# A change to a kernel

A Trainium2 kernel in raw Bass. Each change is traced through the code before it is run; then its result is given, and at the end why.

## The inputs

From the reference program:

~~~python
kernel_name = 'mk_gnn_resnorm_d4_gnn_r32_e98fc3'
~~~

The reference program's inputs, by name, type and shape:

~~~text
x: float32 [50000, 128]
src: int32 [25000]
dst: int32 [25000]
edge_weight: float32 [25000]
L0_gnn_Wm: float32 [257, 128]
L0_gnn_bm: float32 [128]
L0_gnn_W1: float32 [256, 128]
L0_gnn_b1: float32 [128]
L0_gnn_W2: float32 [128, 128]
L0_gnn_b2: float32 [128]
L1_gnn_W_src: float32 [3, 128, 128]
L1_gnn_W_dst: float32 [3, 128, 128]
L1_gnn_att: float32 [3, 128]
L1_gnn_bias: float32 [3, 128]
L2_gnn_weight: float32 [128, 256]
L2_gnn_bias: float32 [128]
L3_gnn_W1: float32 [128, 128]
L3_gnn_as1: float32 [4, 32]
L3_gnn_ad1: float32 [4, 32]
L3_gnn_b1: float32 [128]
L3_gnn_W2: float32 [128, 128]
L3_gnn_as2: float32 [4, 32]
L3_gnn_ad2: float32 [4, 32]
L3_gnn_b2: float32 [128]
L3_gnn_W3: float32 [128, 512]
L3_gnn_as3: float32 [4, 128]
L3_gnn_ad3: float32 [4, 128]
L3_gnn_b3: float32 [128]
~~~

## The kernel

This version passes the check below. Parts that the changes do not touch are left out, as marked.

~~~python
import concourse.bass as bass
from concourse import mybir
from contextlib import ExitStack
F32 = mybir.dt.float32
I32 = mybir.dt.int32
U8 = mybir.dt.uint8
BF16 = mybir.dt.bfloat16
ALU = mybir.AluOpType
ACT = mybir.ActivationFunctionType
P = 128
N, E = 50000, 25000
CH = 512
TILES = CH // P
DL, EL = 4, 5
NCH = -(-N // (CH * DL)) * DL
ECH = -(-E // (CH * EL)) * EL
NP, EP = NCH * CH, ECH * CH
DIT, EIT = NCH // DL, ECH // EL
NT = EP // P
RP = NT // 2
TAB = NP + EP
HEADS = 4
PARTS = 3
EPS = 1e-5
SLOPE = 0.2
FAR = float(1 << 20)
# ... lines 27 to 33 stand in the diff
        self.sem = sem
    def done(self, n):
        return n + (CREDIT + 1)
class Pass:
    def __init__(self, sems, index, per_round):
        self.sems, self.index, self.per_round = sems, index, per_round
    def wait(self, eng, it, lane):
        eng.wait_ge(self.sems[lane], it * self.per_round + (self.per_round + self.index + 1))
# ... lines 42 to 57 stand in the diff
        time = lane * DENSE_ROUND // DL
        for eng, name, takes in DENSE_STEPS:
            if eng == engine:
                steps.append((time % DENSE_ROUND, time // DENSE_ROUND, lane, name))
            time += int(takes)
    return sorted(steps, key=lambda step: step[0])
def build(nc, a, out, dbg):
    ctx = ExitStack()
    with ctx:
# ... lines 67 to 71 left out
            kind = "ExternalOutput" if name in dbg else "Internal"
            return nc.dram_tensor(name, shape, dt, kind=kind).ap()
        node_row = dram("node_row", [NP, 1], I32)
        table = [None] + [dram(f"table{i}", [TAB, P]) for i in range(1, 8)]
        own = {0: dram("own0", [EP, P]), 1: dram("own1", [EP, P]), 5: dram("own5", [EP, P])}
        staged = dram("staged", [EP, P])
        scores = dram("scores", [2 * HEADS, EP])
        work = sb("work", [P, EP + 4 * EL * CH])
        state = work[:, 0:EP]
        def lane_buffers(at, lanes):
            return [work[:, at + l * CH:at + (l + 1) * CH] for l in range(lanes)]
        G, H, A, B = [lane_buffers(EP + i * EL * CH, EL) for i in range(4)]
        names = "z f0 f1 y x1 xs0 xs1 xs2 x4 x5 p5 p6 x7 xo".split()
        d = {nm: lane_buffers(i * DL * CH, DL) for i, nm in enumerate(names)}
        assert len(names) * DL * CH <= EP + 4 * EL * CH
        def rows(buf):
            return buf.rearrange("p (j f) -> p j f", j=TILES)
        same = sb("same", [P, EP + 1], U8)
        ident = sb("ident", [P, P])
        one = sb("one", [1, 1])
        gather_row = sb("gather_row", [P, NT], I32)
        src_col = sb("src_col", [P, NT], I32)
        dst_col = sb("dst_col", [P, NT], I32)
        last_row = sb("last_row", [P, NT], I32)
        idx = [sb(f"idx{l}", [P, TILES], I32) for l in range(EL)]
        idx2 = [sb(f"idx2{l}", [P, TILES], I32) for l in range(EL)]
        shared = sb("shared", [P, EL * CH])
# ... lines 99 to 107 left out
        mats = {nm: sb(nm, [P, P]) for nm in
                "Wd0 Ws0 W1a W1b W2 Wz gS0 gS1 gS2 gD0 gD1 gD2 gB0 gB1 gB2 Wa Wx V1 V2 q0 q1 q2 q3 V3m".split()}
        c = {nm: sb("c_" + nm, [P, 1]) for nm in "bm b1 bz gb0 gb1 gb2 att0 att1 att2 natt0 natt1 natt2 vb1 vb2".split()}
        bc = {"gb2": sb("bc_gb2", [P, P])}
        bias3 = {nm: sb("bias_" + nm, [PARTS * 32, P], BF16) for nm in "b2 l2 b3".split()}
# ... lines 113 to 126 left out
        names_r = "cont contb contz contbz pre suf end".split()
# ... lines 128 to 131 left out
        def tmp(i):
            return work[0:RP, EP + i * 2 * P:EP + (i + 1) * 2 * P]
        T = {nm: tmp(i) for i, nm in enumerate("e s d f b t m w c u di dm".split())}
        bank = [ctx.enter_context(nc.psum_tensor(f"bank{i}", [P, CH], F32)) for i in range(8)]
        def stages(text):
            return {nm: Stage(sem(nm)) for nm in text.split()}
        all_stages = []
        def stage_set(prefix, text):
            got = {nm: Stage(sem(prefix + nm)) for nm in text.split()}
            all_stages.extend(got.values())
            return got
        D = {}
        for engine in ("tensor", "scalar", "vector", "sync"):
            names_ = [name for eng, name, _ in DENSE_STEPS if eng == engine]
            if engine == "sync":
                names_ = names_[:1]
            lane_sems_ = [sem(f"dense_{engine}{l}") for l in range(DL)]
            D.update({nm: Pass(lane_sems_, i, len(names_)) for i, nm in enumerate(names_)})
        LNS = stage_set("sn_", "st var sd rs out")
        E0 = stage_set("e_", "gT a hT s m neg scan h r last")
        GA = stage_set("g_", "idx pre a self b la lb e row stored")
        LA = stage_set("l_", "idx gT a e row stored")
        CA = stage_set("c_", "g h t v relu r rows state last stored")
        CM = stage_set("m_", "idx g t v c last")
        C3 = stage_set("h_", "g h sum t v carry z")
        TL = stage_set("t_", "o y xt x r g state idx")
        s_spread = sem("spread")
        s_phase = sem("phase")
        s_pool = sem("pool_settled")
        s_dve = sem("vector_settled")
        s_w = sem("weights")
# ... lines 163 to 168 left out
        s_z = lane_sems("z_loaded", DL)
        s_zo = lane_sems("dense_store", DL)
# ... lines 171 to 173 left out
        s_ga = lane_sems("gathered", EL)
# ... lines 175 to 200 left out
        def transpose4(src, dst, **kw):
            for j in range(TILES):
                ins = nc.tensor.transpose(dst[:, j * P:(j + 1) * P], src[:, j * P:(j + 1) * P], ident[:, :])
            return ins
        def rows4(src, mat, dst):
            for j in range(TILES):
                ins = nc.tensor.matmul(dst[:, j * P:(j + 1) * P], src[:, j * P:(j + 1) * P], mat[:, :],
                                       start=True, stop=True)
            return ins
        def bias_rows(nm, dst):
            four = bias3[nm][:, :].unsqueeze(1).to_broadcast([PARTS * 32, TILES, P])
            nc.tensor.matmul(dst.rearrange("p (j f) -> p j f", j=TILES), ones3[:, :], four, start=True, stop=False)
        def rows4_add(src, mat, dst, stop):
            for j in range(TILES):
                ins = nc.tensor.matmul(dst[:, j * P:(j + 1) * P], src[:, j * P:(j + 1) * P], mat[:, :],
                                       start=False, stop=stop and j == TILES - 1)
            return ins
# ... lines 218 to 223 left out
        brow = {nm: work[0:PARTS * 32, (19 + i) * P:(20 + i) * P] for i, nm in enumerate(("b2", "l2", "b3"))}
        bpart = work[0:PARTS * 32, 22 * P:22 * P + P // 2].bitcast(BF16)
        MB = EP // 10
# ... lines 227 to 235 left out
        loads = [(mats["Wd0"][:, :], a["L0_gnn_Wm"][0:P, :]), (mats["Ws0"][:, :], a["L0_gnn_Wm"][P:2 * P, :]),
                 (ww[:, :], a["L0_gnn_Wm"][2 * P:2 * P + 1, :]),
                 (mats["W1a"][:, :], a["L0_gnn_W1"][0:P, :]), (mats["W1b"][:, :], a["L0_gnn_W1"][P:2 * P, :]),
                 (mats["W2"][:, :], a["L0_gnn_W2"][:, :]),
                 (tmp_a, a["L2_gnn_weight"][:, 0:P]), (tmp_x, a["L2_gnn_weight"][:, P:2 * P]),
                 (mats["V1"][:, :], a["L3_gnn_W1"][:, :]), (mats["V2"][:, :], a["L3_gnn_W2"][:, :]),
# ... lines 242 to 244 left out
        for l in range(3):
            loads += [(mats[f"gS{l}"][:, :], a["L1_gnn_W_src"][l]), (mats[f"gD{l}"][:, :], a["L1_gnn_W_dst"][l]),
                      (c[f"gb{l}"][:, :], column(a["L1_gnn_bias"][l])), (c[f"att{l}"][:, :], column(a["L1_gnn_att"][l]))]
        loads.append((bc["gb2"][:, :], a["L1_gnn_bias"][2].partition_broadcast(P)))
        for nm, v in (("b2", a["L0_gnn_b2"]), ("l2", a["L2_gnn_bias"]), ("b3", a["L3_gnn_b3"])):
# ... lines 250 to 255 left out
        col_loads = [(src_col[:, :], a["src_col"]), (dst_col[:, :], a["dst_col"]), (nxt_col, a["nxt_col"]),
                     (compact_sb(dR), compact(a["dst_all"][1:1 + EP])), (compact_sb(pR), compact(a["dst_all"][0:EP])),
                     (compact_sb(nR), compact(a["dst_all"][2:2 + EP]))]
# ... lines 259 to 271 left out
        SETUP = "blk0 blk1 mats turned lin fused last node rowmask frow".split()
        def chain(eng, s):
            n = [0]
            def link(ins):
                n[0] += 1
                ins.then_inc(s, 1)
                eng.wait_ge(s, n[0])
            return link
        def setup_vector(dve):
# ... lines 281 to 287 left out
            for nm in ("t0", "f0", "y0", "stored"):
                for l in range(DL):
                    dve.sem_inc(D[nm].sems[l], D[nm].per_round)
            for l in range(DL):
                dve.sem_inc(s_zo[l], 16)
            link(v.memset(same[:, EP:EP + 1], 0))
# ... lines 294 to 304 left out
            link(v.tensor_scalar(last_row[:, :], tcol, FAR, None, ALU.add))
# ... lines 306 to 308 left out
            link(v.tensor_scalar(R["end"][:, :], R["contb"][:, :], -1.0, 1.0, ALU.mult, ALU.add))
# ... lines 310 to 324 left out
            for k in (1, 2, 3):
                link(v.tensor_copy(comb[k][:, 0:HEADS], asd[k][:, HEADS:]))
                link(v.tensor_tensor(comb[k][:, HEADS:], asd[k][:, 0:HEADS], asd[k][:, HEADS:], ALU.add))
            link(v.memset(ones3[:, :], 1.0))
            for nm in ("b2", "l2", "b3"):
# ... lines 330 to 334 left out
            for l in range(3):
                link(v.tensor_tensor(mats[f"gB{l}"][:, :], mats[f"gS{l}"][:, :], mats[f"gD{l}"][:, :], ALU.add))
                link(v.tensor_scalar(c[f"natt{l}"][:, :], c[f"att{l}"][:, :], -1.0, None, ALU.mult))
            for h in range(HEADS):
                link(v.tensor_scalar(mats[f"q{h}"][:, :], V3[:, h * P:(h + 1) * P], 1.0 / HEADS, None, ALU.mult))
            link(v.tensor_tensor(mats["V3m"][:, :], mats["q0"][:, :], mats["q1"][:, :], ALU.add))
            link(v.tensor_tensor(mats["V3m"][:, :], mats["V3m"][:, :], mats["q2"][:, :], ALU.add))
            link(v.tensor_tensor(mats["V3m"][:, :], mats["V3m"][:, :], mats["q3"][:, :], ALU.add))
# ... lines 343 to 346 left out
            link(v.tensor_copy(mats["Wa"][:, :], turned[:, 0:P]))
            link(v.tensor_copy(mats["Wx"][:, :], turned[:, P:2 * P]))
            v.tensor_copy(tcol[:, 0:1], tcol[:, 1:2]).then_inc(s_set, 1)
            dve.wait_ge(s_setp, 2)
            b3 = bank[3]
            link(v.tensor_tensor(mats["Wz"][:, :], b3[:, 0:P], mats["W1a"][:, :], ALU.add))
            link(v.tensor_tensor(c["bz"][:, :], b3[:, P:P + 1], c["b1"][:, :], ALU.add))
            for k in (1, 2):
                link(v.tensor_copy(dst8[k][:, :], b3[:, P + 8 * k:P + 8 * k + 8]))
            for h in range(HEADS):
                link(v.tensor_copy(src8[3][:, h:h + 1], b3[:, P + 32 + 2 * h:P + 33 + 2 * h]))
                link(v.tensor_copy(dst8[3][:, h:h + 1], b3[:, P + 33 + 2 * h:P + 34 + 2 * h]))
            link(v.tensor_tensor(dst8[3][:, HEADS:], src8[3][:, 0:HEADS], dst8[3][:, 0:HEADS], ALU.add))
# ... lines 360 to 366 left out
        def setup_tensor(pe):
# ... lines 368 to 370 left out
            sources = [tmp_a, tmp_x, mats["Wd0"][:, :], mats["V1"][:, :], mats["V2"][:, :]] + \
# ... lines 372 to 376 left out
            b3 = bank[3]
            def T_(i):
                return turned[:, i * P:(i + 1) * P]
            t.matmul(b3[:, 0:P], T_(2), mats["W1b"][:, :], start=True, stop=True)
            t.matmul(b3[:, P:P + 1], mats["W1b"][:, :], c["bm"][:, :], start=True, stop=True)
            for k in (1, 2):
                t.matmul(b3[:, P + 8 * k:P + 8 * k + 8], T_(2 + k), comb[k][:, :], start=True, stop=True)
            for h in range(HEADS):
                last = t.matmul(b3[:, P + 32 + 2 * h:P + 34 + 2 * h], T_(5 + h), asd[3][:, h::HEADS], start=True, stop=True)
# ... lines 386 to 456 left out
        def chunk_rows(tensor, it, lane):
            return tensor[bass.ds(it * (DL * CH) + lane * CH, CH), :].rearrange("(p j) f -> p (j f)", j=TILES)
        def dense_rounds(eng, engine, step):
            schedule = dense_schedule(engine)
            assert all(late <= 1 for _, late, _, _ in schedule)
# ... lines 462 to 470 left out
        def dense_sync(sp):
            rows_of = {"xs0": ("xs0", table[1]), "xs1": ("xs1", table[2]), "xs2": ("xs2", table[3]), "x4": ("out1", table[4]),
                       "p5": ("p5", table[5]), "p6": ("p6", table[6]), "x7": ("x7", table[7]), "xo": ("out3", out)}
            def step(name, it, l):
                if name == "stored":
                    sp.wait_ge(s_zo[l], it * (16 * 8) + 16)
                    sp.sem_inc(D["stored"].sems[l], 1)
                elif name == "z":
                    D["y0"].wait(sp, it, l)
                    settle(sp, s_sync)
                    D["t0"].wait(sp, it, l)
                    settle(sp, s_sync)
                    sp.dma_start(d["z"][l], chunk_rows(a["x"], it + 1, l)).then_inc(s_z[l], 16)
                else:
                    ready, target = rows_of[name]
                    D[ready].wait(sp, it, l)
                    settle(sp, s_sync)
                    sp.dma_start(chunk_rows(target, it, l), d[name][l]).then_inc(s_zo[l], 16)
            for l in range(DL):
                sp.dma_start(d["z"][l], chunk_rows(a["x"], 0, l)).then_inc(s_z[l], 16)
            dense_rounds(sp, "sync", step)
            for l in range(DL):
                sp.wait_ge(s_zo[l], DIT * 16 * 8 + 16)
                sp.wait_ge(s_z[l], (DIT + 1) * 16)
        def dense_tensor(pe):
            turns = {"t0": ("z", None), "t1": ("x1", "out0"), "t2": ("xs0", "xs0"), "t3": ("xs1", "xs1"), "t4": ("x4", "out1"),
                     "t5": ("x5", "out2"), "t6": ("p5", "p5"), "t7": ("p6", "p6"), "t8": ("f0", "f0e")}
            products = {"r0": ("f1", "f1", "W2", "b2"), "r1": ("f0", "f0b", "gS0", None), "r2": ("f1", "f1b", "gS1", None),
                        "r3": ("f0", "f0c", "gS2", None), "r4": ("f1", "f1c", "Wx", "l2"), "r5": ("f0", "f0d", "V1", None),
                        "r6": ("f1", "f1d", "V2", None), "r7": ("f0", "f0e", "V3m", "b3")}
            def step(name, it, l):
                if name == "m0":
                    D["f0"].wait(pe, it, l)
                    nc.tensor.matmul(bank[l][:, :], mats["W1a"][:, :], d["f0"][l], start=True, stop=True)\
                      .then_inc(D[name].sems[l], 1)
                elif name in turns:
                    buf, ready = turns[name]
                    if ready:
                        D[ready].wait(pe, it, l)
                    else:
                        pe.wait_ge(s_z[l], it * 16 + 16)
                        D["x7"].wait_before(pe, it, l)
                    transpose4(d[buf][l], bank[l]).then_inc(D[name].sems[l], 1)
                else:
                    buf, ready, mat, bias = products[name]
                    D[ready].wait(pe, it, l)
                    to = bank[DL + l] if name == "r7" else bank[l]
                    if bias:
                        bias_rows(bias, to)
                        rows4_add(d[buf][l], mats[mat], to, True).then_inc(D[name].sems[l], 1)
                    else:
                        rows4(d[buf][l], mats[mat], to).then_inc(D[name].sems[l], 1)
            dense_rounds(pe, "tensor", step)
        def dense_scalar(act):
            moves = {"f0": ("t0", "f0", None), "f1": ("m0", "f1", "b1"), "f0b": ("t1", "f0", None), "xs0": ("r1", "xs0", None),
                     "f1b": ("t2", "f1", "gb0"), "xs1": ("r2", "xs1", None), "f0c": ("t3", "f0", "gb1"),
                     "xs2": ("r3", "xs2", None), "f1c": ("t4", "f1", None), "f0d": ("t5", "f0", None), "p5": ("r5", "p5", None),
                     "f1d": ("t6", "f1", "vb1"), "p6": ("r6", "p6", None), "f0e": ("t7", "f0", "vb2"), "x7": ("t8", "x7", None)}
            def step(name, it, l):
                if name in moves:
                    ready, buf, bias = moves[name]
                    D[ready].wait(act, it, l)
                    if name == "xs0":
                        D["stored"].wait(act, it, l)
                    if bias:
                        ins = nc.scalar.activation(d[buf][l], bank[l][:, :], ACT.Relu, bias=c[bias][:, :])
                    else:
                        ins = nc.scalar.activation(d[buf][l], bank[l][:, :], ACT.Copy)
                else:
                    D["var" + name[2:]].wait(act, it, l)
                    ins = nc.scalar.activation(sd[:, l, :], mv[:, l, :, 1], ACT.Sqrt, bias=eps[:, :])
                ins.then_inc(D[name].sems[l], 1)
# ... lines 543 to 546 left out
        def norm_scalar(act, LN, lanes, n0):
            for l in range(lanes):
                act.wait_ge(LN["var"].sem, LN["var"].done(n0 + l))
                nc.scalar.activation(sd[:, l, :], mv[:, l, :, 1], ACT.Sqrt, bias=eps[:, :])\
                  .then_inc(LN["sd"].sem, 1)
        def norm_vector(dve, LN, lanes, n0, ready, ready_sem, src, dst):
            v = nc.vector
            for turn in range(lanes + 3):
                l = turn
                if l < lanes:
                    dve.wait_ge(ready_sem, ready(l))
# ... lines 558 to 574 left out
                    for j in range(TILES):
                        last = v.tensor_scalar(dst[l][:, j * P:(j + 1) * P], src[l][:, j * P:(j + 1) * P],
                                               mv[:, l, j, 0:1], rs[:, l, j:j + 1], ALU.subtract, ALU.mult)
                    last.then_inc(LN["out"].sem, 1)
        def over_rows(vec):
            return vec[:, :].unsqueeze(1).to_broadcast([P, TILES, P])
        def dense_vector(dve):
            v = nc.vector
            normed = ["x1", "x4", "x5", "xo"]
            def step(name, it, l):
                y = d["y"][l]
                if name in ("y0", "y2", "y3"):
                    ready, res, from_bank = {"y0": ("r0", "z", l), "y2": ("r4", "x4", l), "y3": ("r7", "x5", DL + l)}[name]
                    D[ready].wait(dve, it, l)
                    if name == "y0":
                        dve.wait_ge(s_z[l], it * 16 + 16)
                        D["out3"].wait_before(dve, it, l)
                    else:
                        D["out1" if name == "y2" else "out2"].wait(dve, it, l)
                    ins = v.tensor_tensor(y, bank[from_bank][:, :], d[res][l], ALU.add)
                elif name == "ya":
                    D["xs2"].wait(dve, it, l)
                    ins = v.tensor_tensor(rows(y), rows(d["xs2"][l]), over_rows(bc["gb2"]), ALU.add)
                elif name == "y1":
                    D["ya"].wait(dve, it, l)
                    ins = v.scalar_tensor_tensor(y, y, 0.0, d["x1"][l], ALU.max, ALU.add)
                elif name.startswith("st"):
                    D["y" + name[2:]].wait(dve, it, l)
                    for j in range(TILES):
                        ins = v.bn_stats(st[:, l, j, :], y[:, j * P:(j + 1) * P])
                elif name.startswith("var"):
                    D["st" + name[3:]].wait(dve, it, l)
                    settle(dve, s_settle)
                    for j in range(TILES):
                        ins = v.bn_aggr(mv[:, l, j, :], st[:, l, j, :])
                elif name.startswith("rs"):
                    D["sd" + name[2:]].wait(dve, it, l)
                    ins = v.reciprocal(rs[:, l, :], sd[:, l, :])
                else:
                    n = int(name[3:])
                    D[f"rs{n}"].wait(dve, it, l)
                    if n == 1:
                        D["stored"].wait(dve, it, l)
                    for j in range(TILES):
                        ins = v.tensor_scalar(d[normed[n]][l][:, j * P:(j + 1) * P], y[:, j * P:(j + 1) * P],
                                              mv[:, l, j, 0:1], rs[:, l, j:j + 1], ALU.subtract, ALU.mult)
                ins.then_inc(D[name].sems[l], 1)
            dense_rounds(dve, "vector", step)
        def gather4(pool, stage, cols, use, it, i2, par, source, free, into=None):
            for l in range(EL):
                n = num(use, it, l)
                for f, lag in free:
                    pool.wait_ge(f.sem, f.done(n - lag))
                    settle(pool, s_dsc)
                nc.gpsimd.tensor_copy(IDX[par][l][:, :], cols[:, bass.ds(it * (EL * TILES) + l * TILES, TILES)])\
                  .then_inc(stage.sem, 1)
                pool.wait_ge(stage.sem, stage.done(n))
                settle(pool, s_dsc)
                for j in range(TILES):
                    pool.indirect_dma_start(rows((into or GG)[par][l])[:, j, :], None, source,
                                            bass.IndirectOffsetOnAxis(ap=IDX[par][l][:, j:j + 1], axis=0))\
# ... lines 636 to 642 stand in the diff
        def spread_mask(e0):
            return same[:, bass.ds(e0 + 1, CH)]
        def put_state(dve, src, it, l, signal):
            e0 = at(it, l)
            nc.vector.scalar_tensor_tensor(state[:, bass.ds(e0, CH)], spread_mask(e0), 0.0, src,
                                           ALU.is_equal, ALU.mult).then_inc(signal.sem, 1)
        TAILS = [dict(bias="b2", res=own[0], base=0, keep=(own[1], 0), mat="gS0", to=table[1]),
                 dict(bias=None, res=own[1], base=0, keep=(table[4], NP), mat=None, to=None),
                 dict(bias="l2", res=table[4], base=NP, keep=(own[5], 0), mat="V1", to=table[5]),
                 dict(bias="b3", res=own[5], base=0, keep=None, mat=None, to=None)]
        MAT_USE = {0: 0, 2: 1}
# ... lines 654 to 673 stand in the diff
            sp.wait_ge(s_st[l], landed("store", phase, k, it) - 16 * dmas("store", phase, k))
            settle(sp, s_sync)
        def rows_out(eng, phase, it, l):
            eng.wait_ge(s_in2[l], landed("load_own", phase, 0, it))
        def stores_landed(sp, phase, k):
            for l in range(EL):
                sp.wait_ge(s_st[l], landed("store", phase, k, EIT - 1))
        def tail_vector(dve, k, it, into, feat, new):
            for l in range(EL):
# ... lines 683 to 689 left out
                nc.vector.tensor_tensor(into[l], bank[l][:, :], H[l], ALU.add).then_inc(TL["y"].sem, 1)
# ... lines 691 to 694 left out
        def tail_scalar(act, k, it, feat, rows_to):
            norm_scalar(act, LNS, EL, it * EL + k * ECH)
            for l in range(EL if k < 3 else 0):
                wait_chunk(act, TL["xt"], num(k, it, l))
                to = feat[l] if feat else state[:, bass.ds(at(it, l), CH)]
                nc.scalar.activation(to, bank[l][:, :], ACT.Copy).then_inc(TL["x"].sem, 1)
# ... lines 701 to 703 left out
        def tail_tensor(pe, k, it, feat, new):
# ... lines 705 to 707 left out
            for l in range(EL if k in MAT_USE else 0):
                wait_chunk(pe, TL["x"], num(k, it, l))
                rows4(feat[l], mats[TAILS[k]["mat"]], bank[l]).then_inc(TL["r"].sem, 1)
        def tail_sync(sp, k, it, new, rows_from):
# ... lines 712 to 717 left out
            for l in range(EL if k in MAT_USE else 0):
                wait_chunk(sp, TL["g"], num(MAT_USE[k], it, l))
                settle(sp, s_sync)
                sp.dma_start(slot_rows(tl["to"], at(it, l), NP), rows(rows_from[l])).then_inc(s_st[l], 16)
        TAIL_PHASE = [("first", 0), ("combine", 2), ("mean", 0), ("heads", 0)]
        def first_sync(sp, use):
# ... lines 724 to 731 left out
            def body(it, more):
                for l in range(EL):
                    rows_free(sp, "first", 0, it, l)
# ... lines 735 to 742 left out
            stores_landed(sp, "first", 0)
        def first_pool(pool, use):
            pass
        def first_tensor(pe, use):
            t = nc.tensor
            with pe.Fori(0, EIT) as it:
                for l in range(EL):
                    pe.wait_ge(s_in[l], landed("load", "first", 0, it))
                    wait_chunk(pe, TL["g"], num(0, it, l) - EL)
                    transpose4(G[l], bank[l]).then_inc(E0["gT"].sem, 1)
                for l in range(EL):
                    pe.wait_ge(s_in2[l], landed("load_own", "first", 0, it))
                    wait_chunk(pe, E0["a"], num(0, it, l))
                    transpose4(H[l], bank[l]).then_inc(E0["hT"].sem, 1)
                for l in range(EL):
                    wait_chunk(pe, E0["s"], num(0, it, l))
                    pe.wait_ge(s_ew[l], it * 16 + 16)
                    t.matmul(bank[l][:, :], mats["Ws0"][:, :], A[l], start=True, stop=False)
                    t.matmul(bank[l][:, :], ww[:, :], ew[:, l * CH:(l + 1) * CH], start=False, stop=True)\
                     .then_inc(E0["m"].sem, 1)
                for l in range(EL):
                    wait_chunk(pe, E0["scan"], num(0, it, l))
                    t.matmul(bank[l][:, :], mats["W1b"][:, :], B[l], start=True, stop=False)
                    t.matmul(bank[l][:, :], mats["Wz"][:, :], state[:, bass.ds(at(it, l), CH)], start=False, stop=True)\
                     .then_inc(E0["h"].sem, 1)
                for l in range(EL):
                    wait_chunk(pe, E0["r"], num(0, it, l))
                    bias_rows("b2", bank[l])
                    rows4_add(A[l], mats["W2"], bank[l], True).then_inc(TL["o"].sem, 1)
                tail_tensor(pe, 0, it, A, B)
        def first_scalar(act, use):
            with act.Fori(0, EIT) as it:
# ... lines 775 to 782 left out
                for l in range(EL):
                    wait_chunk(act, E0["h"], num(0, it, l))
                    nc.scalar.activation(A[l], bank[l][:, :], ACT.Relu, bias=c["bz"][:, :]).then_inc(E0["r"].sem, 1)
                tail_scalar(act, 0, it, A, H)
        def first_vector(dve, use):
# ... lines 788 to 790 left out
            with dve.Fori(0, EIT) as it:
                for l in range(EL):
                    wait_chunk(dve, E0["gT"], num(0, it, l))
                    v.tensor_scalar(G[l], same[:, bass.ds(at(it, l), CH)], -1.0, -NEG, ALU.add, ALU.mult)\
                     .then_inc(E0["neg"].sem, 1)
                for l in range(EL):
# ... lines 797 to 803 left out
                    rows_out(dve, "first", it, l)
                    v.tensor_tensor_scan(B[l], G[l], bank[l][:, :], B[l - 1][:, CH - 1:CH] if l else carry[:, 0:1],
                                         ALU.add, ALU.max).then_inc(E0["scan"].sem, 1)
# ... lines 807 to 810 left out
        def spread_runs(dve, use):
            for i in reversed(range(EIT)):
# ... lines 813 to 815 left out
                nc.vector.tensor_tensor_scan(piece[:, ::-1], mask[:, ::-1], piece[:, ::-1], carry_, ALU.mult, ALU.add)\
# ... lines 817 to 822 left out
        def scores2_sync(sp, k):
            with sp.Fori(0, EIT // 2) as i2:
                for par in range(2):
                    it = i2 * 2 + par
                    for l in range(EL):
                        gathered(sp, "scores2", k, i2, par, l)
# ... lines 829 to 834 left out
                    for l in range(EL):
                        sp.wait_ge(s_st[l], landed("store", "scores2", k, it))
                        sp.sem_inc(GA["stored"].sem, 1)
        def scores2_pool(pool, k):
            with pool.Fori(0, EIT // 2) as i2:
                for par in range(2):
                    it = i2 * 2 + par
                    gather4(pool, GA["idx"], gather_row, k, it, i2, par, table[1 + k], [(GA["pre"], 2 * EL), (GA["stored"], 2 * EL)])
        def scores2_tensor(pe, k):
            t = nc.tensor
            spread_done(pe, k)
            with pe.Fori(0, EIT // 2) as i2:
                for par in range(2):
                    it = i2 * 2 + par
                    for l in range(EL):
                        gathered(pe, "scores2", k, i2, par, l)
                        wait_chunk(pe, GA["row"], num(k, it, l) - EL)
                        t.matmul(bank[l][:, :], mats[f"gD{k}"][:, :], state[:, bass.ds(at(it, l), CH)], start=True, stop=False)
# ... lines 853 to 856 left out
                    for l in range(EL):
                        wait_chunk(pe, GA["a"], num(k, it, l))
                        t.matmul(bank[l][:, :], mats[f"gB{k}"][:, :], state[:, bass.ds(at(it, l), CH)], start=True, stop=True)\
# ... lines 860 to 865 left out
        def scores2_scalar(act, k):
            with act.Fori(0, EIT // 2) as i2:
                for par in range(2):
# ... lines 869 to 875 left out
                    for l in range(EL):
                        wait_chunk(act, GA["stored"], num(k, it, l) - EL)
                        wait_chunk(act, GA["e"], num(k, it, l))
                        nc.scalar.activation(score_rows[l][0:1, :], bank[l][0:1, :], ACT.Copy).then_inc(GA["row"].sem, 1)
        def scores2_vector(dve, k):
            spread_runs(dve, k)
            with dve.Fori(0, EIT) as it:
                for ready, buf, signal in (("a", A, "la"), ("b", B, "lb")):
                    for l in range(EL):
                        wait_chunk(dve, GA[ready], num(k, it, l))
                        nc.vector.scalar_tensor_tensor(buf[l], buf[l], SLOPE, buf[l], ALU.mult, ALU.max)\
                          .then_inc(GA[signal].sem, 1)
        def scores4_sync(sp, k):
            with sp.Fori(0, EIT // 2) as i2:
                for par in range(2):
# ... lines 891 to 899 left out
                    for l in range(EL):
                        sp.wait_ge(s_st[l], landed("store", "scores4", k, it))
                        sp.sem_inc(LA["stored"].sem, 1)
# ... lines 903 to 907 left out
        def scores4_tensor(pe, k):
# ... lines 909 to 922 left out
        def scores4_scalar(act, k):
            with act.Fori(0, EIT // 2) as i2:
                for par in range(2):
# ... lines 926 to 929 left out
                    for l in range(EL):
                        wait_chunk(act, LA["stored"], num(k, it, l) - EL)
# ... lines 932 to 971 left out
        def weights_tensor(pe, u):
# ... lines 973 to 990 left out
        def weights_vector(dve, u):
            v = nc.vector
            for call in calls_of(u):
# ... lines 994 to 996 left out
                def link(name, ins):
                    assert names_[at_[0]] == name
                    at_[0] += 1
                    ins.then_inc(s_vs, 1)
# ... lines 1001 to 1058 left out
        def split(buf, heads):
            return rows(buf) if heads == 1 else buf.rearrange("p (j f) -> p j f", j=TILES * HEADS)
        COMBINES = [(table[1], 1), (table[2], 1), (table[3], 1), (table[5], HEADS), (table[6], HEADS)]
        def combine_sync(sp, k):
            def load(it, before):
                for l in range(EL):
                    if before is not None:
                        wait_chunk(sp, CA["t"], num(k, before, l))
                        settle(sp, s_sync)
                    sp.dma_start(rows(G[l]), slot_rows(staged, at(it, l))).then_inc(s_in[l], 16)
                    if k == 2 and before is not None:
                        wait_chunk(sp, TL["y"], num(1, before, l))
                        settle(sp, s_sync)
                    sp.dma_start(rows(H[l]), slot_rows(COMBINES[k][0], at(it, l), NP)).then_inc(s_in2[l], 16)
            def body(it, more):
                if k == 2:
                    for l in range(EL):
                        wait_chunk(sp, CA["t"], num(k, it, l))
                        settle(sp, s_sync)
                        sp.dma_start(rows(H[l]), slot_rows(TAILS[1]["res"], at(it, l))).then_inc(s_in2[l], 16)
# ... lines 1079 to 1082 left out
                else:
                    for l in range(EL):
                        wait_chunk(sp, CA["rows"], num(STEP_USE[k], it, l))
                        settle(sp, s_sync)
                        sp.dma_start(slot_rows(STEPS[k]["to"], at(it, l), NP), rows(A[l])).then_inc(s_st[l], 16)
                for l in range(EL):
                    sp.wait_ge(s_st[l], landed("store", "combine", k, it))
                    sp.sem_inc(CA["stored"].sem, 1)
# ... lines 1091 to 1094 left out
        def combine_pool(pool, k):
            heads = COMBINES[k][1]
            with pool.Fori(0, EIT) as it:
                for l in range(EL):
                    pool.wait_ge(s_in2[l], landed("load_own", "combine", k, it) - (16 if k == 2 else 0))
# ... lines 1100 to 1102 left out
        def combine_vector(dve, k):
            v = nc.vector
            heads = COMBINES[k][1]
# ... lines 1106 to 1108 left out
            with dve.Fori(0, EIT) as it:
                for l in range(EL):
                    dve.wait_ge(s_in[l], landed("load", "combine", k, it))
                    v.tensor_tensor(split(G[l], heads), split(G[l], heads), weight_ap(alpha, it, l, heads), ALU.mult)\
                     .then_inc(CA["g"].sem, 1)
                for l in range(EL):
# ... lines 1115 to 1118 left out
                    wait_chunk(dve, CA["stored"], num(k, it, l) - EL)
# ... lines 1120 to 1136 left out
        def combine_scalar(act, k):
            if k == 2:
                sqrt_table()
            with act.Fori(0, EIT) as it:
                for l in range(EL):
# ... lines 1142 to 1144 left out
                    nc.scalar.activation(B[l], A[l], ACT.Relu, bias=c[STEPS[k]["bias"]][:, :]).then_inc(CA["relu"].sem, 1)
# ... lines 1146 to 1152 left out
        def combine_tensor(pe, k):
            with pe.Fori(0, EIT) as it:
                for l in range(EL):
# ... lines 1156 to 1161 left out
                    for buf in (G, H):
                        for j in range(TILES):
                            last = nc.tensor.matmul(bank[l][:, j * P:(j + 1) * P], buf[l][:, j * P:(j + 1) * P], ident[:, :],
                                                    start=(buf is G and j == 0), stop=(buf is H and j == TILES - 1),
                                                    is_transpose=True)
                    last.then_inc(CA["t"].sem, 1)
                for l in range(EL):
# ... lines 1169 to 1171 left out
                    elif STEPS[k]["mat"]:
                        rows4(B[l], mats[STEPS[k]["mat"]], bank[l]).then_inc(CA["r"].sem, 1)
# ... lines 1174 to 1179 left out
        def mean_sync(sp, k):
            with sp.Fori(0, EIT // 2) as i2:
                for par in range(2):
                    it = i2 * 2 + par
                    for l in range(EL):
                        rows_free(sp, "mean", 0, it, l)
                        sp.dma_start(rows(H[l]), slot_rows(TAILS[2]["res"], at(it, l), TAILS[2]["base"])).then_inc(s_in2[l], 16)
                    tail_sync(sp, 2, it, A, H)
            stores_landed(sp, "mean", 0)
# ... lines 1189 to 1193 left out
        def mean_vector(dve, k):
# ... lines 1195 to 1198 left out
            with dve.Fori(0, EIT // 2) as i2:
                for par in range(2):
                    it = i2 * 2 + par
                    for l in range(EL):
                        gathered(dve, "mean", 0, i2, par, l)
                        v.tensor_tensor(rows(GS[par][l]), rows(GS[par][l]), weight_ap(mean_w, it, l, 1), ALU.mult)\
                         .then_inc(CM["g"].sem, 1)
                    for l in range(EL):
# ... lines 1207 to 1210 left out
                        rows_out(dve, "mean", it, l)
                        wait_chunk(dve, CM["t"], num(0, it, l))
                        v.tensor_tensor_scan(A[l], same[:, bass.ds(at(it, l), CH)], bank[l][:, :],
                                             A[l - 1][:, CH - 1:CH] if l else carry[:, 0:1], ALU.mult, ALU.add)\
# ... lines 1215 to 1227 left out
        def mean_tensor(pe, k):
            with pe.Fori(0, EIT // 2) as i2:
                for par in range(2):
# ... lines 1231 to 1235 left out
                    for l in range(EL):
                        wait_chunk(pe, CM["v"], num(0, it, l))
                        wait_chunk(pe, CM["c"], num(0, it, l))
                        bias_rows("l2", bank[l])
                        rows4_add(A[l], mats["Wa"], bank[l], False)
                        rows4_add(B[l], mats["Wx"], bank[l], True).then_inc(TL["o"].sem, 1)
# ... lines 1242 to 1245 left out
        BH, AH = (B, B2), (A0, A1)
        def heads_sync(sp, k):
            with sp.Fori(0, EIT) as it:
# ... lines 1249 to 1254 left out
                for l in range(EL):
                    wait_chunk(sp, TL["y"], num(3, it, l) - EL)
                    settle(sp, s_sync)
                    sp.dma_start(rows(RES[l]), slot_rows(TAILS[3]["res"], at(it, l))).then_inc(s_ew[l], 16)
        def heads_pool(pool, k):
            first_it = 0
            def products(it, h):
                for l in range(EL):
                    if h == 0:
                        pool.wait_ge(s_in2[l], landed("load_own", "heads", 0, it))
                        settle(pool, s_dsc)
                    wait_chunk(pool, C3["sum"], head_num(it, h, l) - 2 * EL)
# ... lines 1267 to 1298 left out
        def heads_vector(dve, k):
# ... lines 1300 to 1303 left out
            def body(it, others_before):
                for h in range(HEADS):
                    for l in range(EL):
# ... lines 1307 to 1309 left out
                        v.tensor_tensor(BH[h % 2][l], BH[h % 2][l], AH[h % 2][l], ALU.add).then_inc(C3["sum"].sem, 1)
                    for l in range(EL):
# ... lines 1312 to 1315 left out
                        v.tensor_tensor_scan(A[l], same[:, bass.ds(at(it, l), CH)], bank[l % 3][:, :],
                                             carry[:, h:h + 1], ALU.mult, ALU.add).then_inc(C3["v"].sem, 1)
                for l in range(EL):
# ... lines 1319 to 1321 left out
                    v.tensor_tensor(SUM_ROWS[l], bank[3 + l][:, :], RES[l], ALU.add).then_inc(TL["y"].sem, 1)
# ... lines 1323 to 1330 left out
        def heads_scalar(act, k):
            def weigh(it, h):
                for l in range(EL):
                    if h == 0:
                        act.wait_ge(s_in[l], landed("load", "heads", 0, it))
                    wait_chunk(act, C3["t"], head_num(it, h, l) - 2 * EL)
                    for j in range(TILES):
                        w = alpha[:, bass.ds(it * (EL * TILES * HEADS) + ((l * TILES + j) * HEADS + h), 1)]
                        ins = nc.scalar.activation(BH[h % 2][l][:, j * P:(j + 1) * P], G[l][:, j * P:(j + 1) * P],
                                                   ACT.Copy, scale=w)
                    ins.then_inc(C3["g"].sem, 1)
# ... lines 1342 to 1357 left out
        def heads_tensor(pe, k):
            with pe.Fori(0, EIT) as it:
                for h in range(HEADS):
                    for l in range(EL):
                        n = head_num(it, h, l)
                        wait_chunk(pe, C3["sum"], n)
                        wait_chunk(pe, C3["v"], n - 2)
                        transpose4(BH[h % 2][l], bank[l % 3]).then_inc(C3["t"].sem, 1)
                    for l in range(EL):
                        n = head_num(it, h, l)
                        wait_chunk(pe, C3["carry"], n)
                        if h == 0:
# ... lines 1370 to 1376 stand in the diff
            setup_sync(sp)
            end_phase(sp)
            dense_sync(sp)
            end_phase(sp, not ORDER)
            run = dict(first=first_sync, scores2=scores2_sync, scores4=scores4_sync,
                       weights=weights_sync, combine=combine_sync, mean=mean_sync, heads=heads_sync)
            for i, (phase, k) in enumerate(ORDER):
                run[phase](sp, k)
                end_phase(sp, i == len(ORDER) - 1)
        @block.gpsimd
        def _(pool):
# ... lines 1388 to 1390 left out
            end_phase(pool, not ORDER)
            run = dict(first=first_pool, scores2=scores2_pool, scores4=scores4_pool,
                       weights=weights_pool, combine=combine_pool, mean=mean_pool, heads=heads_pool)
            for i, (phase, k) in enumerate(ORDER):
                run[phase](pool, k)
                end_phase(pool, i == len(ORDER) - 1)
        @block.scalar
        def _(act):
# ... lines 1399 to 1401 left out
            end_phase(act, not ORDER)
            run = dict(first=first_scalar, scores2=scores2_scalar,
                       scores4=scores4_scalar, weights=weights_scalar, combine=combine_scalar, mean=mean_scalar,
                       heads=heads_scalar)
            for i, (phase, k) in enumerate(ORDER):
                run[phase](act, k)
                end_phase(act, i == len(ORDER) - 1)
        @block.vector
        def _(dve):
# ... lines 1411 to 1413 left out
            end_phase(dve, not ORDER)
            run = dict(first=first_vector, scores2=scores2_vector,
                       scores4=scores4_vector, weights=weights_vector, combine=combine_vector, mean=mean_vector,
                       heads=heads_vector)
            for i, (phase, k) in enumerate(ORDER):
                run[phase](dve, k)
                end_phase(dve, i == len(ORDER) - 1)
        @block.tensor
        def _(pe):
# ... lines 1423 to 1425 left out
            end_phase(pe, not ORDER)
            run = dict(first=first_tensor, scores2=scores2_tensor,
                       scores4=scores4_tensor, weights=weights_tensor, combine=combine_tensor, mean=mean_tensor,
                       heads=heads_tensor)
            for i, (phase, k) in enumerate(ORDER):
                run[phase](pe, k)
                end_phase(pe, i == len(ORDER) - 1)
# ... lines 1433 to 1436 left out
def kernel(**inputs):
# ... lines 1438 to 1441 left out
    x = _np.zeros((NP + DL * CH, P), _np.float32)
    x[:N] = inputs["x"]
    src = _np.zeros(EP, _np.int32)
    src[:E] = inputs["src"]
    dst_all = _np.full(EP + 2, N, _np.int32)
    dst_all[0], dst_all[EP + 1] = -1, -1
    dst_all[1:E + 1] = inputs["dst"]
    ew = _np.zeros(EP, _np.float32)
# ... lines 1450 to 1452 left out
    arrays = {"x": x, "src_col": by_tile(src), "dst_col": by_tile(dst_all[1:EP + 1]), "nxt_col": by_tile(dst_all[2:]),
# ... lines 1454 to 1462 left out
~~~

## The check

Each version is built for the chip and then run in the instruction-level simulator with its race detector on. The run must end, and the outputs must be finite and agree with the reference within bounds. A version can fail by a data race, a semaphore race, a deadlock, NaN or inf, wrong values, a read of memory that it has not written, or a refusal by the build. The simulator fills memory that was never written with NaN and refuses most reads of bytes that still belong to an earlier tile.

## Change 1, to the kernel above

~~~diff
--- before.py
+++ after.py
@@ -27,7 +27,6 @@
 NEG = -3.0e38
 CREDIT = 2 * EL
 ENGINES = 5
-STOP = 99
 DEBUG = ()
 class Stage:
     def __init__(self, sem):
@@ -42,16 +41,16 @@
     def wait_before(self, eng, it, lane):
         eng.wait_ge(self.sems[lane], it * self.per_round + (self.index + 1))
 DENSE_STEPS = [step.split(":") for step in (
-    "sync:stored:0 tensor:t0:4 scalar:f0:8 tensor:m0:9 scalar:f1:7 tensor:r0:11 vector:y0:9 "
-    "vector:st0:8 vector:var0:5 scalar:sd0:3 vector:rs0:2 vector:out0:11 sync:z:0 "
-    "tensor:t1:5 scalar:f0b:7 tensor:r1:9 scalar:xs0:8 tensor:t2:5 scalar:f1b:7 tensor:r2:9 scalar:xs1:8 sync:xs0:0 "
-    "tensor:t3:5 scalar:f0c:7 tensor:r3:9 scalar:xs2:8 sync:xs1:0 vector:ya:7 vector:y1:7 sync:xs2:0 "
-    "vector:st1:8 vector:var1:5 scalar:sd1:3 vector:rs1:2 vector:out1:11 sync:x4:0 "
-    "tensor:t4:5 scalar:f1c:8 tensor:r4:11 vector:y2:9 vector:st2:8 vector:var2:5 scalar:sd2:3 vector:rs2:2 vector:out2:11 "
-    "tensor:t5:5 scalar:f0d:7 tensor:r5:9 scalar:p5:8 tensor:t6:5 scalar:f1d:7 tensor:r6:9 scalar:p6:8 sync:p5:0 "
-    "tensor:t7:5 scalar:f0e:7 tensor:t8:4 scalar:x7:1 sync:p6:0 tensor:r7:10 sync:x7:0 vector:y3:9 "
-    "vector:st3:8 vector:var3:5 scalar:sd3:3 vector:rs3:2 vector:out3:11 sync:xo:0").split()]
-DENSE_ROUND = 560
+    "sync:stored:0 tensor:t0:7 scalar:f0:8 tensor:m0:11 scalar:f1:8 tensor:r0:14 vector:y0:12 "
+    "vector:st0:14 vector:var0:9 scalar:sd0:5 vector:rs0:7 vector:out0:16 sync:z:0 "
+    "tensor:t1:7 scalar:f0b:8 tensor:r1:12 scalar:xs0:9 tensor:t2:7 scalar:f1b:8 tensor:r2:12 scalar:xs1:9 sync:xs0:0 "
+    "tensor:t3:7 scalar:f0c:8 tensor:r3:12 scalar:xs2:9 sync:xs1:0 vector:ya:12 vector:y1:12 sync:xs2:0 "
+    "vector:st1:14 vector:var1:9 scalar:sd1:5 vector:rs1:7 vector:out1:16 sync:x4:0 "
+    "tensor:t4:7 scalar:f1c:8 tensor:r4:14 vector:y2:12 vector:st2:14 vector:var2:9 scalar:sd2:5 vector:rs2:7 vector:out2:16 "
+    "tensor:t5:7 scalar:f0d:8 tensor:r5:12 scalar:p5:9 tensor:t6:7 scalar:f1d:8 tensor:r6:12 scalar:p6:9 sync:p5:0 "
+    "tensor:t7:7 scalar:f0e:8 tensor:t8:7 scalar:x7:0 sync:p6:0 tensor:r7:14 sync:x7:0 vector:y3:12 "
+    "vector:st3:14 vector:var3:9 scalar:sd3:5 vector:rs3:7 vector:out3:16 sync:xo:0").split()]
+DENSE_ROUND = 483
 def dense_schedule(engine):
     steps = []
     for lane in range(DL):
@@ -636,7 +635,7 @@
                         .then_inc(s_gather[par][l], 16)
         GG, IDX, s_gather = (G, H), (idx, idx2), (s_ga, s_gb)
         def gathered(eng, phase, k, i2, par, l):
-            before = sum(dmas("gathered", *p) for p in FULL_ORDER[:FULL_ORDER.index((phase, k))])
+            before = sum(dmas("gathered", *p) for p in ORDER[:ORDER.index((phase, k))])
             eng.wait_ge(s_gather[par][l], i2 * (16 * TILES) + (16 * before * (EIT // 2) + 16 * TILES))
         def wait_chunk(eng, stage, n):
             eng.wait_ge(stage.sem, stage.done(n))
@@ -654,20 +653,20 @@
         STEPS = {0: dict(bias="gb0", mat="gS1", to=table[2]), 1: dict(bias="gb1", mat="gS2", to=table[3]),
                  2: dict(bias="gb2"), 3: dict(bias="vb1", mat="V2", to=table[6]), 4: dict(bias="vb2", mat=None, to=table[7])}
         STEP_USE = {0: 0, 1: 1, 3: 2, 4: 3}
-        FULL_ORDER = [("first", 0), ("weights", 0)]
+        ORDER = [("first", 0), ("weights", 0)]
         for k in range(3):
-            FULL_ORDER += [("scores2", k), ("weights", 1 + k), ("combine", k)]
-        FULL_ORDER += [("mean", 0)]
+            ORDER += [("scores2", k), ("weights", 1 + k), ("combine", k)]
+        ORDER += [("mean", 0)]
         for k in range(2):
-            FULL_ORDER += [("scores4", k), ("weights", 4 + k), ("combine", 3 + k)]
-        FULL_ORDER += [("scores4", 2), ("weights", 6), ("heads", 0)]
+            ORDER += [("scores4", k), ("weights", 4 + k), ("combine", 3 + k)]
+        ORDER += [("scores4", 2), ("weights", 6), ("heads", 0)]
         def dmas(what, phase, k):
             return {"store": {"first": 2, "scores2": 2, "scores4": 2, "combine": 1, "mean": 2},
                     "load": {"first": 1, "combine": 1, "heads": 1},
                     "load_own": {"first": 1, "combine": 2 if k == 2 else 1, "mean": 1, "heads": 1},
                     "gathered": {"scores2": TILES, "mean": TILES, "scores4": TILES}}[what].get(phase, 0)
         def landed(what, phase, k, it):
-            before = sum(dmas(what, *p) for p in FULL_ORDER[:FULL_ORDER.index((phase, k))])
+            before = sum(dmas(what, *p) for p in ORDER[:ORDER.index((phase, k))])
             per = dmas(what, phase, k)
             return it * (16 * per) + 16 * (before * EIT + per + (what == "store"))
         def rows_free(sp, phase, k, it, l):
@@ -1370,7 +1369,6 @@
                             wait_chunk(pe, TL["y"], num(3, it, l) - EL)
                             bias_rows("b3", bank[3 + l])
                         rows4_add(A[l], mats[f"q{h}"], bank[3 + l], h == HEADS - 1).then_inc(C3["z"].sem, 1)
-        ORDER = FULL_ORDER[:STOP]
         cz = [1]
         @block.sync
         def _(sp):
~~~

### Trace

1. Hunks in order.
 - Hunk 1 deletes the constant `STOP = 99`.
 - Hunk 2 rewrites the durations in `DENSE_STEPS` and sets `DENSE_ROUND` from 560 to 483. Step names, engines and list order stay the same. It touches only the issue order from `dense_schedule`, and so the lane semaphores `dense_<engine><l>` and banks `l` and `DL + l`.
 - Hunk 3 makes `gathered` read `ORDER` in place of `FULL_ORDER`.
 - Hunk 4 renames the list to `ORDER`, in its building and in `landed`.
 - Hunk 5 deletes `ORDER = FULL_ORDER[:STOP]`.

2. Rename: does the name exist before each use, and is the list the same? The length is 2 + 9 + 1 + 6 + 3 = 21 entries. `FULL_ORDER[:99]` therefore held all 21, so the old `ORDER` equalled `FULL_ORDER`. `gathered` and `landed` look the name up when called, from the engine blocks, after `ORDER += [("scores4", 2), ("weights", 6), ("heads", 0)]`. No printed line still uses `STOP` or `FULL_ORDER`. Counts such as `before` are unchanged, so hunks 1, 3, 4 and 5 are neutral on the printed lines.

3. New start times for lane 0, adding each `takes`:
 - `t0` 0, `f0` 7, `m0` 15, `f1` 26, `r0` 34, `y0` 48, `st0` 60, `var0` 74, `sd0` 83, `rs0` 88, `out0` 95, `t1` 111.
 - The third line adds 72 (to 183), the fourth 60 (243), the fifth 51 (294), the sixth 92 (386) and the seventh 72 (458).
 - `t7` 458, `f0e` 465, `t8` 473, `x7` 480, `r7` 480, `y3` 494, `st3` 506, `var3` 520, `sd3` 529, `rs3` 534, `out3` 541, end 557.

4. Does `assert all(late <= 1 ...)` refuse it? Lane starts are 0, 120, 241 and 362. The latest time is 362 + 557 = 919, below 2 * 483 = 966, so `late` is at most 1 and the assertion holds. No build refusal comes from here.

5. Do two rounds of one lane now overlap? The old durations sum to 48 + 29 + 58 + 43 + 29 + 62 + 58 + 36 + 29 = 392, under 560, so a lane's round ended before its next began. The new sum of 557 exceeds 483 by 74. The tail of round `it` is thus laid over the head of round `it + 1` in the same lane. The body of `dense_rounds` is left out. Its assertion and the `late` field read as follows: a step with `late` 1 is issued in the body of the following round, for the previous iteration.

6. Scalar order for lane 0, by `time % DENSE_ROUND`: `f0` at 7 (late 0), `f1` at 26 (late 0), `sd3` at 529 - 483 = 46 (late 1), `sd0` at 83. Within the body for round 1 the queue holds `f0(1)`, then `f1(1)`, then `sd3(0)`. `x7` at 480 still belongs to its own body, before `f0(1)`.

7. Do the semaphores tolerate that order? All steps of tensor, scalar or vector in one lane share one semaphore: `D.update({nm: Pass(lane_sems_, i, len(names_)) ...})`. A wait asks for `it * per_round + (per_round + index + 1)`, which presumes increments in list order. Scalar has 19 steps: `f0 f1 sd0 f0b xs0 f1b xs1 f0c xs2 sd1 f1c sd2 f0d p5 f1d p6 f0e x7 sd3`. The setup credit is `dve.sem_inc(D[nm].sems[l], D[nm].per_round)` with `f0` in the name list, so it starts at 19.
 - Round 0 issues 18 of them, all but `sd3(0)`, bringing the count to 37.
 - `f0(1)` brings it to 38.
 - `m0(1)` on the tensor queue does `D["f0"].wait(pe, it, l)`, asking 1 * 19 + 19 + 0 + 1 = 39.
 - `f1(1)` on scalar does `D["m0"].wait`, so it waits for `m0(1)`.
 - The missing increment is `sd3(0)`, which sits behind `f1(1)` on the scalar queue.

8. Can anything else supply count 39? Lane semaphores are separate per lane, `sem(f"dense_{engine}{l}")`, so other lanes do not touch it. The tensor count could release `f1(1)` early if an out-of-order tensor step raised it. Tensor steps of lane 0 end with `r7` at 480, late 0, so tensor order stays regular. With 13 + 4 = 17 tensor steps (`t0..t8`, `m0`, `r0..r7` give 9 + 1 + 8 = 18; the first figure was wrong, 18 stands), the credit of 18 plus round 0's 18 gives 36, and `t0(1)` makes 37. `m0` has index 1, so `f1(1)` asks 18 + 18 + 2 = 38. That needs exactly `m0(1)`. The circle is closed: `f1(1)` waits for `m0(1)`, `m0(1)` waits for a scalar count of 39, and that increment is queued after `f1(1)`. The Trainium skill's PSUM page states that ScalarE and VectorE queues are strict FIFO, so `sd3(0)` cannot pass.

9. The vector queue checked independently. Lane 0 positions: `y3` 11, `st3` 23, `var3` 37 (all late), `y0` 48 (late 0), `rs3` 51 and `out3` 58 (late). So `y0(1)` is issued before `rs3(0)` and `out3(0)`. Its lines include `D["out3"].wait_before(dve, it, l)`, that is `it * per_round + (index + 1)`. Vector has 21 steps and `out3` has index 20, so round 1 asks 21 + 21 = 42. The credit of 21 plus the 19 steps `y0..var3` of round 0 gives 40. The other two are behind the wait on the same queue, so this is a second circle even without the first.

10. First round: `y0(0)` asks 21 and the credit meets it. `m0(0)` asks 20, met by 19 + `f0(0)`. The first round runs, and the trouble begins in round 1. The chunk count is `NCH` = ceil(50000 / 2048) * 4 = 100 and the round count is `DIT` = 25, so round 1 does exist.

11. Other lanes: lane 1 has `f1` at 146 and `sd3` at 649 - 483 = 166, `y0` at 168 and `out3` at 178. Lane 3 has `f1` at 388 and `sd3` at 891 - 483 = 408. The inversion is the same everywhere, so no lane rescues the order.

12. Does an earlier fault come first? Up to round 1 each lane's steps still run in list order and keep their waits. `x7` at 480 precedes the next `t0`, whose `D["x7"].wait_before` protects bank `l`. `r7` uses bank `DL + l`. No race shows on the printed lines before the stall.

13. Weighing: the rename is harmless. The shortened round makes a lane overlap itself, while the shared counting semaphores and FIFO queues need list order. The scalar/tensor circle in round 1 holds on every schedule, and the `y0`/`out3` inversion is a second certain one. One unseen piece is the body of `dense_rounds`. The forecast is a deadlock in the dense phase.

Verdict before the run: it deadlocks (chance of passing: 4 in 100).

### Result

The version deadlocked.

~~~text
DeadlockException: Deadlock detected!
simulate(): machine quiescent with 10 timeline(s) still parked — deadlock:
  Core 0: PE waits for ACT, ACT waits for PE.
  The program has branches, so an instruction said to be still to come may never run.
  Core 0: PE is stuck at I-15346 (Matmult, kernel.py:503): dense_scalar0 (Sem104) is 38 and must be >= 39. ACT I-7516 (Activation, kernel.py:537) adds 1 on each pass of its loop, and ACT is stuck in that loop at I-7535; 19 more instructions would add to it.
  Core 0: ACT is stuck at I-7535 (Activation, kernel.py:535): dense_tensor0 (Sem100) is 37 and must be >= 38. PE I-15333 (Matmult, kernel.py:202) adds 1 on each pass of its loop, and PE is stuck in that loop at I-15346; 17 more instructions would add to it.
  Core 0: SP is stuck at I-205 (EventSemaphore): dense_store0 (Sem197) is 112 and must be >= 144. SP I-229 (DMACopy, kernel.py:487) would add 16, but comes 8 instructions after this wait, on the same engine; 9 more instructions would add to it.
  Core 0: PL is stuck at I-4220 (Drain): phase (Sem179) is 6 and must be >= 10. SP I-508 (Drain, just before kernel.py:728) would add 1, but comes 153 instructions after I-205, where SP is stuck; 108 more instructions would add to it.
  Core 0: DVE is stuck at I-19795 (FusedRegOps, just before kernel.py:593): dense_tensor0 (Sem100) is 37 and must be >= 39. PE I-15333 (Matmult, kernel.py:202) adds 1 on each pass of its loop, and PE is 
~~~

## Trying a fix

Step 8 found it: PE's `dense_scalar0` 38 of 39 is `m0(1)`, ACT's `dense_tensor0` 37 of 38 is `f1(1)`, with `sd3(0)` queued behind. `DENSE_ROUND = 483` is at fault. The new durations put `xo` at 557, which must precede the next `stored`, so 560 serves.

~~~diff
--- before.py
+++ after.py
@@ -51,5 +51,5 @@
     "tensor:t7:7 scalar:f0e:8 tensor:t8:7 scalar:x7:0 sync:p6:0 tensor:r7:14 sync:x7:0 vector:y3:12 "
     "vector:st3:14 vector:var3:9 scalar:sd3:5 vector:rs3:7 vector:out3:16 sync:xo:0").split()]
-DENSE_ROUND = 483
+DENSE_ROUND = 560
 def dense_schedule(engine):
     steps = []
~~~

With 560 every lane's last step, `xo` at 557, comes before its next `stored`, so all engines keep list order in each lane. Lane 3 starts at 420 and ends at 977, below 1120, so the assertion holds. The new durations and the rename stay. The remaining risk is the unprinted body of `dense_rounds`, because lane 1 now likely has late steps as well; the counts are unchanged. Chance of passing: 94 in 100.

The patched version passed the check.

The run confirms that 560 cures the deadlock with the new durations and the rename kept; the patched version was not run on a chip. It gives up the shorter round and the overlap of a lane with its own next round. `stored` could be listed later, with its name kept for the credit, but `sd3` at 529 against `f0` at 7 would still need a round above 522. The rename alone was not tried.

## Why change 1 failed

The code's rule: each engine and lane has one count, and a wait for list position `index` holds only if increments come in list order, across the wrap as well. SP's stores obey it too through `stored`. The old durations sum to 392, so a round of 560 kept that order. The PSUM page's strict FIFO for ScalarE supports the circle. A chip would hang too.

The trace in hindsight. The forecast of a deadlock was right, and steps 5 to 8 decided it. The trace missed a circle on SP: in lane 0 `stored` at 0 asks for stores that `x7` (494 - 483 = 11) and `xo` (557 - 483 = 74) of the round before issue later on the same queue. Step 9's circle was not reached: DVE is parked on `dense_tensor0`, the `r0` wait, which precedes the `out3` wait in `y0`. Step 5 read the left-out body of `dense_rounds` from its assertion, and both runs fit that reading. The message shows nothing of the inversions that step 11 lists for other lanes.

To carry over. When step durations or the round length of a wrapped schedule change, compute each late step modulo the round and check that it still precedes every next-round step of its lane that adds to the same count, and any next-round step whose counted wait needs its increment, on every queue including the DMA issuer.
